# A change to a kernel

A Trainium2 kernel in raw Bass. Each change is traced through the code before it is run; then its result is given, and at the end why.

## The inputs

The reference program's inputs, by name, type and shape:

~~~text
x: float32 [6250, 256]
src: int32 [100000]
dst: int32 [100000]
L0_gnn_Wl1: float32 [256, 256]
L0_gnn_Wr1: float32 [256, 256]
L0_gnn_att1: float32 [4, 64]
L0_gnn_b1: float32 [256]
L0_gnn_Wl2: float32 [256, 256]
L0_gnn_Wr2: float32 [256, 256]
L0_gnn_att2: float32 [4, 64]
L0_gnn_b2: float32 [256]
L1_gnn_W: float32 [8, 256, 32]
L1_gnn_a: float32 [8, 64]
~~~

## The kernel

This version passes the check below. Parts that the changes do not touch are left out, as marked.

~~~python
from contextlib import ExitStack
import concourse.bass as bass
from concourse import mybir
P = 128
GI = 16
Q = 4
K4 = GI // Q
ATT0 = K4 - 1
D = 256
ROW = D + 8
WIN = 9 * GI - 1
BIG = 1e30
SLOPE = 0.2
EPS = 1e-5
ALU = mybir.AluOpType
ACT = mybir.ActivationFunctionType
AX = mybir.AxisListType
F32 = mybir.dt.float32
BF16 = mybir.dt.bfloat16
I32 = mybir.dt.int32
DVE = mybir.EngineType.DVE
PE = mybir.EngineType.PE
def sizes(n_nodes, n_edges):
    tiles = -(-n_nodes // P)
    chunks = n_edges // P + 1
    while (chunks + tiles - 1) % (2 * GI):
        chunks += 1
    return tiles, chunks, chunks + tiles - 1
def cut(n):
    blocks = next(b for b in range(1, n + 1) if n % b == 0 and n // b <= P)
    return blocks, n // blocks
def gnn_program(nc, x, src, dst, wl1, wr1, att1, b1, wl2, wr2, att2, b2, w_gat, a_gat, out):
    N = out.shape[0]
    CHUNKS = dst.shape[0]
    TILES = x.shape[0] // P
    ITEMS = CHUNKS + TILES - 1
    NG = ITEMS // GI
    NB, BS = cut(ITEMS)
    CB, CS = cut(CHUNKS)
    assert NG % 2 == 0 and NG >= 4 and N % P and TILES >= 4
    FB = 4
    LAST = N - (TILES - 1) * P
    tab = [nc.dram_tensor(f"table{l}", (TILES * P, ROW), F32, kind="Internal").ap() for l in range(3)]
    hx_dram = nc.dram_tensor("hx_dram", (TILES * P, D), F32, kind="Internal").ap()
    idx_dram = nc.dram_tensor("idx_dram", (NG, P, GI), I32, kind="Internal").ap()
    rel_dram = nc.dram_tensor("rel_dram", (ITEMS, P), BF16, kind="Internal").ap()
    key_dram = nc.dram_tensor("key_dram", (ITEMS * P + 2,), F32, kind="Internal").ap()
    flag_dram = nc.dram_tensor("flag_dram", (ITEMS, 4 * P), F32, kind="Internal").ap()
    with ExitStack() as ctx:
        def sb(name, shape, dt=F32):
            return ctx.enter_context(nc.sbuf_tensor(name, shape, dt))
        def psum(name, shape):
            return ctx.enter_context(nc.psum_tensor(name, shape, F32))
        def sem(name):
            return ctx.enter_context(nc.semaphore(name))
        x3 = sb("x3", [P, TILES, 3, D], BF16)
# ... lines 57 to 60 left out
        G = sb("gathered", [P, 2, GI, ROW])
# ... lines 62 to 64 left out
        ident = sb("ident", [P, P])
# ... lines 66 to 72 left out
        DT = sb("DT", [P, 2, GI * P], BF16)
# ... lines 74 to 78 left out
        reluT = sb("reluT", [P, 5, D])
# ... lines 80 to 98 left out
        g_at = [0]
        def in_g(*shape):
            words = 1
            for n in shape:
                words *= n
            a = G[:].rearrange("p b i r -> p (b i r)")[:, g_at[0]:g_at[0] + words]
            g_at[0] += words
            return a if len(shape) == 1 else a.rearrange("p (a c) -> p a c", a=shape[0])
        W = sb("W", [P, 2, 544])
        attb = sb("attb", [P, 2, D])
        bias = sb("bias", [P, D])
        ident_b = in_g(P // 2).bitcast(BF16)
        minus_b = in_g(P // 2).bitcast(BF16)
        hbuf = in_g(4, D)
        hT = in_g(2, D)
        zsum = in_g(2, 8)
        own = in_g(4, ROW)
        res = in_g(8, D)
        xr, r1, zs, ex = (res[:, 2 * n:2 * n + 2, :] for n in range(4))
        tmp = in_g(8, D)
        nd = in_g(6, 4 * TILES)
        att_pos = nd.rearrange("p s n -> p (s n)")[:, 0:D]
        small = in_g(32, 8).rearrange("p (s b) k -> p s b k", s=4)
        assert g_at[0] <= 2 * GI * ROW
        xls = sb("xls", [P, 2, ROW])
        pool_pad = sb("pool_pad", [P, 8])
        pZ = psum("pZ", [P, 2, 512])
        pS = psum("pS", [P, 4, 512])
        pL = psum("pL", [P, 512])
        pM = psum("pM", [P, 512])
        pX, pR = pS[:, 0:2], pS[:, 2:4]
        at = [0]
        def carve(words):
            a = acc_mem[:, at[0]:at[0] + words]
            at[0] += words
            assert at[0] <= acc_mem.shape[1]
            return a
# ... lines 136 to 145 left out
        KI = max(ITEMS, P)
# ... lines 147 to 167 left out
        w_in = sem("w_in")
# ... lines 169 to 178 left out
        xls_ready = sem("xls_ready")
        xr_ready = sem("xr_ready")
# ... lines 181 to 185 left out
        s3_step = sem("s3_step")
        p0_ready = sem("p0_ready")
        p1_ready = sem("p1_ready")
        sub1_done = sem("sub1_done")
        sub2_done = sem("sub2_done")
        self_z = sem("self_z")
        self_relu = sem("self_relu")
        self_scored = sem("self_scored")
        sum_ready = sem("sum_ready")
        merge_in = sem("merge_in")
        merge_exp = sem("merge_exp")
        node_step = sem("node_step")
        bias_step = sem("bias_step")
        stat_step = sem("stat_step")
# ... lines 200 to 202 left out
        o_ready = sem("o_ready")
# ... lines 204 to 209 left out
        acc_read = sem("acc_read")
# ... lines 211 to 221 left out
        att_ready = sem("att_ready")
# ... lines 223 to 247 left out
        def heads(l):
            return 8 if l == 2 else 4
        def landed_need(l, gh):
            return (gh + (l * (NG // 2) + 1)) * 16
        def tally():
            seen = []
            def of(signal):
                return next((c for c in seen if c[0] is signal), None)
            def up(signal, n=1):
                c = of(signal)
                if c is None:
                    c = [signal, 0]
                    seen.append(c)
                c[1] += n
                return c[1]
            def settle(eng, *signals):
                for signal in signals or [c[0] for c in seen]:
                    c = of(signal)
                    if c and c[1]:
                        eng.sem_inc(signal, -c[1])
                        c[1] = 0
            def state():
                return [c[1] for c in seen if c[1]]
# ... lines 271 to 284 left out
        def weighed(i, b, second, late):
            if i < GI // 2:
                return (b, i + GI // 2) if late else None
            return (1 - b, i - GI // 2) if second else None
        def take(eng, *counts):
            for signal, n in counts:
                if n:
                    eng.sem_inc(signal, -n)
        HALF = [(TILES + 1) // 2, TILES // 2]
        QUARTER = [(TILES + 3 - b) // 4 for b in range(4)]
        EIGHTH = [(TILES + 7 - b) // 8 for b in range(8)]
        def tiles(eng, *parts, ring=2, apart=0):
            deepest = max(lag for _, lag in parts)
            def step(j, bit):
                for f, lag in parts:
                    b = (bit - lag) % ring
                    h = j + (bit - lag - b) // ring
                    t = h * ring + b
                    if not static(j) or 0 <= t < TILES:
                        f(t, b, h)
            lead = max(1 + (deepest + ring - 1) // ring, apart // ring)
            for t in range(ring * lead):
                step(t // ring, t % ring)
            with eng.Fori(lead, TILES // ring) as j:
                for bit in range(ring):
                    step(j, bit)
            for t in range(TILES // ring * ring, TILES + deepest):
                step(t // ring, t % ring)
        def pair(t):
            return 1 if static(t) and t == TILES - 1 else 2
        def by_two(b, h):
            return b % 2, h * 4 + b // 2
        def by_four(b, h):
            return b % 4, h * 2 + b // 4
        def static(v):
            return isinstance(v, int)
        def per_h(ap, H):
            return ap[:, 0:GI * H].rearrange("p (h i) -> p i h", h=H)
        def by_turn(ap, H):
            return ap.rearrange("p (a h k) -> p a h k", a=Q, h=8)[:, :, 0:H, :]
        def heads_first(row):
            return row.rearrange("o (a h k) -> o h k a", a=Q, h=8)[:, 0:4]
        def in_turns(ap):
            return ap.rearrange("o h (k a) -> o h k a", a=Q)
        def relu_slot(i):
            return reluT[:, 4 if i % (2 * Q) == Q else i % Q, :]
        def part(t, n):
            return x3[:, bass.ds(t, 1), n, :].rearrange("p o c -> p (o c)")
        def att_column(q):
            return attpad[:, q, ATT0:ATT0 + 4 * K4].rearrange("p (h k) -> p h k", k=K4)[:, :, 0]
        def turned_block(k):
            return (pL, pM)[k // FB][:, k % FB * BS:(k % FB + 1) * BS]
        def z_slot(i):
            return pZ[:, i % 2, 0:D]
        @block.sync
        def _(sp):
# ... lines 341 to 364 left out
            def attention_blocks(l):
                att = (att1, att2)[l]
                with nc.allow_non_contiguous_dma(reason="256 attention weights as columns"):
                    for h in range(4):
                        r, q = h % 2, h // 2
                        sp.dma_start(attpad[r * 64:(r + 1) * 64, q, ATT0 + K4 * h:ATT0 + 1 + K4 * h],
                                     att[h:h + 1, :].rearrange("o c -> c o")).then_inc(att_in, 16)
            def rows(t):
                return bass.ds(t * P, P)
            def node_loads(l, *more):
# ... lines 375 to 390 left out
                def store(t, b, h):
                    T = t + l * TILES
                    if l == 3:
                        sp.wait_ge(h_ready, t + (2 * TILES + 1))
                        if static(t) and t == TILES - 1:
                            sp.dma_start(out[t * P:N, :], hbuf[0:LAST, b % 4, :]).then_inc(out_stored[b % 4], 16)
                        else:
                            sp.dma_start(out[rows(t), :], hbuf[:, b % 4, :]).then_inc(out_stored[b % 4], 16)
                        return
                    sp.wait_ge(xls_ready, T + 1)
                    sp.dma_start(tab[l][rows(t), :], xls[:, b % 2, :]).then_inc(stored[b % 2], 16)
                def keep(t, b, h):
                    sp.wait_ge(h_ready, t + (TILES + 1))
                    sp.dma_start(hx_dram[rows(t), :], hbuf[:, b % 4, :]).then_inc(hx_stored[b % 4], 16)
# ... lines 405 to 413 left out
            def group_loads(l):
                H = heads(l)
# ... lines 416 to 486 left out
        def _(pool):
# ... lines 488 to 496 left out
            for b in range(NB):
                for to, frm in ((g_dst, dst), (g_src, src)):
                    nc.gpsimd.indirect_dma_start(
                        out=to[:, b, :], out_offset=None, in_=frm,
                        in_offset=bass.IndirectOffsetOnAxis(ap=ki[0:BS, 0, b:b + 1], axis=0)).then_inc(pre_gather, 16)
            def carry_wait(word=0):
                nc.gpsimd.tensor_tensor(pool_pad[:, word:word + 1], zeros[:, 0:1], zeros[:, 0:1], ALU.add)
            def node_pool(l):
                def clear(t, b, h):
                    if not (static(t) and t == 0 and l == 1):
                        pool.wait_ge(acc_zero, t + (l - 1) * TILES)
                    pool.wait_ge(acc_read, t + ((l - 1) * TILES + 1))
                    carry_wait(1)
                    if l == 2:
                        nc.gpsimd.tensor_copy(s3[:, bass.ds(t, 1), :, :].rearrange("p o s c -> p (o s c)"),
                                              zeros[:, 0:1].to_broadcast([P, 3 * WIN])).then_inc(s3_zero, 1)
                    nc.gpsimd.tensor_copy(acc[:, bass.ds(t, 1), :].rearrange("p o r -> p (o r)"),
                                          zeros[:, 0:1].to_broadcast([P, ROW])).then_inc(acc_zero, 1)
                def rest(t, b, h):
                    if not (static(t) and t == 0):
                        pool.wait_ge(split_done, t)
                    pool.wait_ge(xr_ready, t + 1)
                    carry_wait(2)
                    nc.gpsimd.tensor_tensor(r1[:, b, :], xr[:, b, :], part(t, 0), ALU.subtract).then_inc(rest_done, 1)
                def low(t, b, h):
                    pool.wait_ge(middle_done, t + 1)
                    carry_wait(3)
                    nc.gpsimd.tensor_tensor(part(t, 2), r1[:, b, :], part(t, 1), ALU.subtract).then_inc(split_done, 1)
                def later_rest(t, b, h):
                    if not static(t) or t >= OWN:
                        rest(t, b, h)
                def later_low(t, b, h):
                    if not static(t) or t >= OWN:
                        low(t, b, h)
                def residual(t, b, h):
                    pool.wait_ge(res_in[b], (h + (l - 2) * EIGHTH[b] + 1) * 16)
                    pool.wait_ge(acc_read, t + ((l - 1) * TILES + 1))
                    nc.gpsimd.tensor_tensor(tmp[:, b, :], tmp[:, b, :], res[:, b, :], ALU.add).then_inc(sum_ready, 1)
                if l == 2:
                    pool.wait_ge(edge_done, 2)
                if l == 0:
                    tiles(pool, (later_low, 2), (later_rest, 1), apart=8)
                elif l == 1:
                    tiles(pool, (clear, 0))
                elif l == 2:
                    tiles(pool, (residual, 0), (clear, 0), ring=8)
                else:
                    tiles(pool, (residual, 0), ring=8)
                    return
                pool.wait_ge(mm_done, (l + 1) * TILES)
                if l == 0:
                    pool.wait_ge(split_done, TILES)
                if l < 2:
                    pool.wait_ge(self_ready, (l + 1) * TILES)
                if l > 0:
                    pool.wait_ge(h_ready, l * TILES)
                if l == 2:
                    for b in range(4):
                        pool.wait_ge(hx_stored[b], 16 * QUARTER[b])
                for b in range(2):
                    pool.wait_ge(stored[b], 16 * HALF[b] * (l + 1))
            def gathers(l):
                nc.gpsimd.sem_inc(slots_free, (2 * GI, 2 * GI - 7, 1)[l])
                def body(gh, b):
                    pool.wait_ge(idx_in[b], 16)
                    take(pool, (idx_in[b], 16))
                    for i in range(GI):
                        if l < 2 or i % 4 == 0:
                            pool.wait_ge(slots_free, 1)
                            take(pool, (slots_free, 1))
                        nc.gpsimd.indirect_dma_start(
                            out=G[:, b, i, :], out_offset=None, in_=tab[l],
                            in_offset=bass.IndirectOffsetOnAxis(ap=idx[:, b, i:i + 1], axis=0)).then_inc(landed[b][i], 16)
                pool.addr_align(256, max_nops=0)
                with pool.Fori(0, NG // 2) as j:
# ... lines 572 to 578 left out
        def _(act):
# ... lines 580 to 599 left out
            def node_act(l):
                def exponent(t, b, h):
                    act.wait_ge(o_ready, t + 1)
                    if not (static(t) and t < 2):
                        act.wait_ge(h_ready, t - 1)
                    nc.scalar.activation(ex[:, b, :], tmp[:, b, :], ACT.Exp).then_inc(elu_exp, 1)
                def normal(t, b, h):
                    act.wait_ge(var_ready, t + ((l - 2) * TILES + 1))
                    b4, h4 = by_four(b, h)
                    if not (static(t) and t < 4):
                        if l == 2:
                            act.wait_ge(h_turned, t + (l * TILES - 3))
                            act.wait_ge(hx_stored[b4], h4 * 16)
                        else:
                            act.wait_ge(out_stored[b4], h4 * 16)
                    nc.scalar.activation(hbuf[:, b4, :], tmp[:, b, :], ACT.Identity, scale=small[:, 3, b, 0:1],
                                         bias=small[:, 3, b, 1:2]).then_inc(h_ready, 1)
                def root(t, b, h):
                    if b % 2:
                        return
                    n = pair(t)
                    act.wait_ge(mean_ready, n)
                    take(act, (mean_ready, n))
                    nc.scalar.activation(small[:, 3, b:b + n, 2], small[:, 1, b:b + n, 1], ACT.Sqrt, bias=eps_col[:]).then_inc(std_ready, 1)
                def turned(t, b, h):
                    b, h = by_two(b, h) if l == 2 else (b, h)
                    act.wait_ge(h_turned, t + (l * TILES + 1))
                    if not (l == 0 and static(t) and t < 2):
                        act.wait_ge(mm_done, t + (l * TILES - 1))
                    nc.scalar.activation(hT[:, b, :], pZ[:, b, 0:D], ACT.Copy).then_inc(ht_ready, 1)
                def products(t, b, h):
                    T = t + l * TILES
# ... lines 632 to 644 left out
                    width = ROW if l == 2 else D + 4
                    nc.scalar.activation(xls[:, b, 0:width], pX[:, b, 0:width], ACT.Copy).then_inc(xls_ready, 1)
                    if l == 0:
                        nc.scalar.activation(xr[:, b, :], pR[:, b, 0:D], ACT.Copy)
                        nc.scalar.activation(part(t, 0), pR[:, b, 0:D], ACT.Copy).then_inc(xr_ready, 1)
                def middle(t, b, h):
                    act.wait_ge(rest_done, t + 1)
                    nc.scalar.activation(part(t, 1), r1[:, b, :], ACT.Copy).then_inc(middle_done, 1)
                def part0(t, b, h):
                    act.wait_ge(mm_done, t + (TILES + 1))
                    nc.scalar.activation(part(t, 0), pR[:, b, 0:D], ACT.Copy).then_inc(p0_ready, 1)
                def part1(t, b, h):
                    act.wait_ge(sub1_done, t + 1)
                    nc.scalar.activation(part(t, 1), pR[:, b, 0:D], ACT.Copy).then_inc(p1_ready, 1)
                def part2(t, b, h):
                    act.wait_ge(sub2_done, t + 1)
                    nc.scalar.activation(part(t, 2), pR[:, b, 0:D], ACT.Copy).then_inc(xr_ready, 1)
                def self_rise(t, b, h):
                    act.wait_ge(self_z, t + 1)
                    if not (static(t) and t < 2):
                        act.wait_ge(self_scored, t - 1)
                    nc.scalar.activation(reluT[:, b, :], pL[:, 0:D], ACT.Relu).then_inc(self_relu, 1)
                def merge(t, b, h):
                    late = EARLY - 1 if l == 1 else EARLY - 2
                    if static(t) and t in (0, late):
                        part = slice(0, 4 * EARLY) if t == 0 else slice(4 * EARLY, 4 * TILES)
                        act.wait_ge(merge_in, 2 * l - (1 if t == 0 else 0))
                        for k in range(2):
                            ins = nc.scalar.activation(nd[:, 3 + k, part], nd[:, 3 + k, part], ACT.Exp)
                        ins.then_inc(merge_exp, 1)
                if l == 0:
                    tiles(act, (turned, 0), (products, 1), (middle, 2), (indices, 0), apart=APART)
                elif l == 1:
                    tiles(act, (merge, 0), (part0, 3), (turned, 2), (products, 3), (part1, 3), (self_rise, 4), (exponent, 0), (part2, 3))
                elif l == 2:
                    tiles(act, (merge, 0), (normal, 6), (root, 4), (products, 7), (turned, 6), ring=8)
                else:
                    tiles(act, (normal, 6), (root, 4), ring=8)
            def edge_act(l):
                H = heads(l)
                def linear(r):
                    if l == 2:
                        nc.scalar.activation(per_h(lin, 8), G[:, r, :, D:ROW], ACT.Copy).then_inc(lin_ready, 1)
                    else:
                        nc.scalar.activation(by_turn(lin[:], 8), G[:, r, :, D:ROW].rearrange("p (k a) h -> p a h k", a=Q), ACT.Copy).then_inc(lin_ready, 1)
                up, settle, state = tally()
                def body(gh, b, first, second, late):
                    c = 1 - b
                    for i in range(GI):
# ... lines 694 to 699 left out
                        if second and i == 0:
                            act.wait_ge(logits_done, up(logits_done))
                            nc.scalar.activation(cT[:], pL[:, 0:P], ACT.Copy).then_inc(logits_ready, 1)
                            nc.scalar.activation(first_row[:, 0:1], DT[:, c, 0:1], ACT.Copy).then_inc(logits_copied, 1)
                        if second and i == 6:
                            act.wait_ge(dif_turned, up(dif_turned))
                            if l == 2:
                                nc.scalar.activation(G[:, c, :, D:ROW], per_h(pM[:, P:2 * P], H), ACT.Exp).then_inc(ex_ready, 1)
                            else:
                                nc.scalar.activation(G[:, c, :, D:D + H].rearrange("p (k a) h -> p a h k", a=Q), by_turn(pM[:, P:2 * P], H),
# ... lines 710 to 743 left out
        def _(pe):
# ... lines 745 to 752 left out
            def row_turn(bank, colf):
                for b in range(NB):
                    mm = nc.tensor.transpose(bank[0:1, b // FB, (b % FB) * BS:(b % FB + 1) * BS], colf(b), ident[0:BS, 0:BS])
                return mm
            def block_turn(tile):
                for k in range(NB):
                    mm = nc.tensor.transpose(turned_block(k), tile[:, k, :], ident[0:BS, 0:BS])
                return mm
            row_turn(pX, lambda b: kf[0:BS, b:b + 1]).then_inc(pre_pe, 1)
            pe.wait_ge(pre_act, 1)
            def indices(t, b, h):
                if static(t) and t == REL_TURNED:
                    pe.wait_ge(pre_v, PV_REL)
                    block_turn(rel).then_inc(pre_pe, 1)
                if static(t) and t == SRC_TURNED:
                    pe.wait_ge(pre_act, 2)
                    block_turn(srcf).then_inc(pre_pe, 1)
                if static(t) and t == LAST_TURNED:
                    pe.wait_ge(pre_v, PV_FLAG)
                    pe.wait_ge(pre_act, 3)
                    block_turn(lastf).then_inc(pre_pe, 1)
            def node_pe(l):
# ... lines 775 to 780 left out
                def turn_h(t, b, h):
                    T = t + l * TILES
                    if l == 0:
                        pe.wait_ge(h_in[b], (h + 1) * 16)
                    else:
                        pe.wait_ge(h_ready, t + ((l - 1) * TILES + 1))
                    if not (l == 0 and static(t) and t < 2):
                        pe.wait_ge(ht_ready, T - 1)
                    two = b % 2
                    for q in range(2):
                        mm = nc.tensor.transpose(pZ[:, two, q * P:(q + 1) * P], hbuf[:, b, q * P:(q + 1) * P], ident[:])
                    mm.then_inc(h_turned, 1)
                def products(t, b, h):
                    T = t + l * TILES
                    b = b % 2
                    pe.wait_ge(ht_ready, T + 1)
                    if not (l == 0 and static(t) and t < 2):
                        pe.wait_ge(xls_ready, T - 1)
                    if l < 2 and not (l == 0 and static(t) and t < 2):
                        pe.wait_ge(xr_ready, T - 1)
                    width = 272 if l == 2 else D + 4
                    for q in range(2):
                        mm = nc.tensor.matmul(pX[:, b, 0:width], hT[:, b, q * P:(q + 1) * P], W[:, q, 0:width],
                                              start=(q == 0), stop=(q == 1))
                    if l < 2:
                        for q in range(2):
                            mm = nc.tensor.matmul(pR[:, b, 0:D], hT[:, b, q * P:(q + 1) * P], W[:, q, D + 4:2 * D + 4],
                                                  start=(q == 0), stop=(q == 1))
                    mm.then_inc(mm_done, 1)
                def rest1(t, b, h):
                    pe.wait_ge(p0_ready, t + 1)
                    nc.tensor.matmul(pR[:, b, 0:D], minus_b, part(t, 0), start=False, stop=True,
                                     skip_group_check=True).then_inc(sub1_done, 1)
                def rest2(t, b, h):
                    pe.wait_ge(p1_ready, t + 1)
                    nc.tensor.matmul(pR[:, b, 0:D], minus_b, part(t, 1), start=False, stop=True,
                                     skip_group_check=True).then_inc(sub2_done, 1)
                def self_sum(t, b, h):
                    pe.wait_ge(xr_ready, t + (TILES + 1))
                    pe.wait_ge(xls_ready, t + (TILES + 1))
                    if not (static(t) and t == 0):
                        pe.wait_ge(self_relu, t)
                    for q in range(2):
                        half = slice(q * P, (q + 1) * P)
                        for n in range(3):
                            nc.tensor.matmul(pL[:, half], x3[:, bass.ds(t, 1), n, half].rearrange("p o c -> p (o c)"), ident_b,
                                             start=(n == 0), stop=False)
                        mm = nc.tensor.matmul(pL[:, half], xls[:, b, half], ident[:], is_transpose=True, start=False, stop=True)
                    mm.then_inc(self_z, 1)
                def self_score(t, b, h):
                    pe.wait_ge(self_relu, t + 1)
                    if static(t) and t == 0:
                        pe.wait_ge(att_ready, 2)
                    pe.wait_ge(self_ready, t + TILES)
                    for q in range(2):
                        mm = nc.tensor.matmul(pM[:, 0:4], reluT[:, b, q * P:(q + 1) * P], att_column(q), start=(q == 0), stop=(q == 1))
                    mm.then_inc(self_scored, 1)
                if l == 0:
                    tiles(pe, (turn_h, 0), (products, 1), (indices, 0), apart=APART)
                elif l == 1:
                    tiles(pe, (self_sum, 4), (rest1, 3), (products, 2), (rest2, 3), (self_score, 4), (turn_h, 1))
                else:
                    tiles(pe, (products, 1), (turn_h, 0), ring=4)
            def edge_pe(l):
                H = heads(l)
                if l != 1:
                    pe.wait_ge(split_done, TILES + l // 2)
                if l < 2:
                    pe.wait_ge(xr_ready, (l + 1) * TILES)
                    pe.wait_ge(self_ready, (l + 1) * TILES)
                    pe.wait_ge(att_ready, l + 1)
                up, settle, state = tally()
                settled = {3: wg_done, 4: added, 5: relu_done, 7: scan_done, 9: carry_ready, 10: dif_ready, 11: dt_ready, 12: fx_ready, 13: lin_ready,
# ... lines 854 to 859 left out
                    def load_tiles():
                        tk.extend(nc.values_load_multi_w_load_instructions(
                            t_row[0:1, bass.ds(k0 + len(tk), 4)], engines=(PE,), min_val=0, max_val=TILES - 1,
                            skip_runtime_bounds_check_because="t_k is a tile number by construction")[1])
# ... lines 864 to 889 left out
                    def scores(k, more):
                        pe.wait_ge(relu_done, up(relu_done, more))
                        for q in range(2):
                            for a in range(Q):
                                nc.tensor.matmul(pL[a * (P // Q):(a + 1) * (P // Q), 0:P], attpad[:, q, ATT0 - k:ATT0 - k + P // Q],
                                                 relu_slot(Q * k + a)[:, q * P:(q + 1) * P], start=(k == 0 and q == 0), stop=False)
# ... lines 896 to 951 left out
        def _(dve):
            v = nc.vector
            n_pre = [0]
            def pre(ins, mark=None):
                n_pre[0] += 1
                ins.then_inc(pre_v, 1)
                dve.wait_ge(pre_v, n_pre[0])
                assert mark is None or mark == n_pre[0], (mark, n_pre[0])
# ... lines 960 to 1024 left out
            def clear_sums():
                dve.wait_ge(pre_flag, 16)
                dve.wait_ge(pre_rel, 16)
                dve.wait_ge(pre_act, 4)
                pre(v.memset(acc_mem[:, 0:TILES * ROW], 0.0), PV_END)
            n_w = [0]
            def wlink(ins):
                n_w[0] += 1
                ins.then_inc(w_step, 1)
                dve.wait_ge(w_step, n_w[0])
            def column_sums(l, q, s):
                H = heads(l)
                o = D + 8 * s
                wtmp = tmp[:, 0, :] if l == 0 else wtmp1
                wlink(v.tensor_tensor(wtmp, W[:, q, 0:D], attb[:, s, :], ALU.mult))
                wlink(v.tensor_reduce(W[:, q, o:o + H], wtmp.rearrange("p (h c) -> p h c", h=H), AX.X, ALU.add))
                if l < 2:
                    wlink(v.tensor_scalar(W[:, q, o:o + H], W[:, q, o:o + H], SLOPE, None, ALU.mult))
            def first_weights():
                dve.wait_ge(w_in, W_IN[0])
                for q in range(2):
                    column_sums(0, q, 0)
                v.tensor_scalar(att_pos, attb[:, 0, :], 1.0 - SLOPE, None, ALU.mult).then_inc(w_ready, 1)
            def identities():
                v.tensor_copy(ident_b, ident[:])
                v.tensor_scalar(minus_b, ident[:], -1.0, None, ALU.mult).then_inc(w_ready, 1)
            def scale_attention(l):
                dve.wait_ge(att_in, 64 * (l + 1))
                v.tensor_scalar(attpad[:], attpad[:], 1.0 - SLOPE, None, ALU.mult).then_inc(att_ready, 1)
            def node_dve(l):
                H = heads(l - 1)
                HT = H * TILES
# ... lines 1057 to 1059 left out
                def dlink(ins):
                    n_den[0] += 1
                    ins.then_inc(den_step, 1)
                    dve.wait_ge(den_step, n_den[0])
# ... lines 1064 to 1085 left out
                def hv(ap):
                    return ap.rearrange("p (h c) -> p h c", h=H)
                def of_tile(ap, t):
                    return ap[:, bass.ds(t, 1), :].rearrange("p o h -> p (o h)").unsqueeze(2).to_broadcast([P, H, D // H])
                def combine(t, b, h):
                    merged(t, b, h)
                    if static(t) and t == EARLY - 1:
                        denominators(slice(EARLY, TILES), 1)
                def merged_two(t, b, h):
# ... lines 1095 to 1098 left out
                    def by_head(ap):
                        return ap.rearrange("p n (h c) -> p n h c", h=H)
                    def spread_heads(ap):
                        return ap[:, bass.ds(t, n), :].unsqueeze(3).to_broadcast([P, n, H, D // H])
# ... lines 1103 to 1105 left out
                    if l == 3:
                        v.tensor_tensor(by_head(tmp[:, of, :]), by_head(num), spread_heads(rd), ALU.mult).then_inc(acc_read, n)
                    else:
                        b4, h4 = by_four(b, h)
# ... lines 1110 to 1113 left out
                        v.tensor_tensor(mine, mine, spread_heads(wx), ALU.mult)
                        v.tensor_tensor(by_head(tmp[:, of, :]), by_head(num), spread_heads(wn), ALU.mult).then_inc(node_step, n)
                        dve.wait_ge(node_step, t + ((l - 1) * TILES + n))
                        v.tensor_tensor(tmp[:, of, :], tmp[:, of, :], rows, ALU.add).then_inc(bias_step, n)
                        dve.wait_ge(bias_step, t + n)
                        v.tensor_tensor(tmp[:, of, :], tmp[:, of, :], bias[:].unsqueeze(1).to_broadcast([P, n, D]), ALU.add).then_inc(acc_read, n)
                    if static(t) and t == EARLY - 2:
                        denominators(slice(EARLY, TILES), 1)
                def merged(t, b, h):
# ... lines 1123 to 1128 left out
                    if l == 3:
                        v.tensor_tensor(hv(to), hv(num), of_tile(rd, t), ALU.mult).then_inc(acc_read, 1)
                        return
                    dve.wait_ge(own_in[b], (h + (l - 1) * (HALF[b] if b < 2 else 0) + 1) * 16)
                    v.tensor_tensor(hv(own[:, b, 0:D]), hv(own[:, b, 0:D]), of_tile(wx, t), ALU.mult)
                    v.tensor_tensor(hv(to), hv(num), of_tile(wn, t), ALU.mult).then_inc(node_step, 1)
                    dve.wait_ge(node_step, t + ((l - 1) * TILES + 1))
                    v.tensor_tensor(to, to, own[:, b, 0:D], ALU.add).then_inc(acc_read, 1)
                    if l == 1:
                        dve.wait_ge(acc_read, t + 1)
                        v.tensor_tensor(to, to, bias[:], ALU.add).then_inc(o_ready, 1)
                        if static(t) and t == 2:
                            scale_attention(1)
                def stats(t, b, h):
                    dve.wait_ge(sum_ready, t + ((l - 2) * TILES + 1))
                    if not (static(t) and t < 8):
                        dve.wait_ge(h_ready, t + ((l - 1) * TILES - 7))
                    v.bn_stats(small[:, 0, b, 0:6], tmp[:, b, :]).then_inc(stat_step, 1)
                    dve.wait_ge(stat_step, 1)
                    v.bn_aggr(small[:, 1, b, 0:2], small[:, 0, b, 0:6]).then_inc(mean_ready, 1)
                    take(dve, (stat_step, 1))
                def finish(t, b, h):
                    if b % 2:
                        return
                    n = pair(t)
                    dve.wait_ge(std_ready, 1)
                    take(dve, (std_ready, 1))
                    to = small[:, 3, b:b + n, :]
                    v.reciprocal(to[:, :, 0], to[:, :, 2]).then_inc(rstd_step, 1)
                    dve.wait_ge(rstd_step, 1)
                    take(dve, (rstd_step, 1))
                    v.scalar_tensor_tensor(to[:, :, 1], small[:, 1, b:b + n, 0], -1.0, to[:, :, 0], ALU.mult, ALU.mult).then_inc(var_ready, n)
                def elu(t, b, h):
                    dve.wait_ge(elu_exp, t + 1)
                    if not (static(t) and t < 2):
                        dve.wait_ge(h_turned, t + (l * TILES - 1))
                    v.tensor_scalar(ex[:, b, :], ex[:, b, :], 1.0, -1.0, ALU.min, ALU.add).then_inc(elu_step, 1)
                    dve.wait_ge(elu_step, t + 1)
                    v.scalar_tensor_tensor(hbuf[:, b, :], tmp[:, b, :], 0.0, ex[:, b, :], ALU.max, ALU.add).then_inc(h_ready, 1)
                def self_add(t, b, h):
                    dve.wait_ge(self_scored, t + 1)
                    dve.wait_ge(xls_ready, t + (TILES + 1))
                    mine = selfs[:, bass.ds(t, 1), :].rearrange("p o h -> p (o h)")
                    v.tensor_tensor(mine, pM[:, 0:4], mine, ALU.add).then_inc(self_ready, 1)
                def self_score(t, b, h):
                    T = t
                    dve.wait_ge(xls_ready, T + 1)
                    dve.wait_ge(xr_ready, T + 1)
                    z = zs[:, b, :]
                    v.tensor_tensor(z, xls[:, b, 0:D], xr[:, b, :], ALU.add).then_inc(self_step, 1)
                    dve.wait_ge(self_step, T * 3 + 1)
                    v.scalar_tensor_tensor(z, z, 0.0, att_pos, ALU.max, ALU.mult).then_inc(self_step, 1)
                    dve.wait_ge(self_step, T * 3 + 2)
                    v.tensor_reduce(zsum[:, b, 0:4], z.rearrange("p (h c) -> p h c", h=4), AX.X, ALU.add).then_inc(self_step, 1)
                    dve.wait_ge(self_step, T * 3 + 3)
                    v.tensor_tensor(selfs[:, bass.ds(t, 1), :].rearrange("p o h -> p (o h)"), zsum[:, b, 0:4], xls[:, b, D:D + 4],
                                    ALU.add).then_inc(self_ready, 1)
                def own_rest(t, b, h):
                    if static(t) and t < OWN:
                        if t > 1:
                            dve.wait_ge(split_done, t - 1)
                        v.tensor_tensor(r1[:, b, :], xr[:, b, :], part(t, 0), ALU.subtract).then_inc(rest_done, 1)
                def own_low(t, b, h):
                    if static(t) and t < OWN:
                        dve.wait_ge(middle_done, t + 1)
                        v.tensor_tensor(part(t, 2), r1[:, b, :], part(t, 1), ALU.subtract).then_inc(split_done, 1)
                if l == 1:
                    identities()
                if l > 0:
                    denominators(slice(0, EARLY), 0)
                if l == 0:
                    tiles(dve, (self_score, 0), (own_low, 2), (own_rest, 0), (indices, 0), apart=APART)
                elif l == 1:
                    tiles(dve, (combine, 0), (elu, 1), (self_add, 4))
                else:
                    tiles(dve, (finish, 6), (merged_two, 0), (stats, 4), ring=8)
                if l == 2:
                    def rows_of(n):
                        return s3[:, :, n, GI - 1:WIN].rearrange("p t (h i) -> p t h i", i=GI)[:, :, :, 0]
                    def slink(ins, n):
                        ins.then_inc(s3_step, 1)
                        dve.wait_ge(s3_step, n)
                    dve.wait_ge(xls_ready, 3 * TILES)
                    dve.wait_ge(s3_zero, TILES)
                    slink(v.tensor_copy(rows_of(0), s_all), 1)
# ... lines 1214 to 1217 left out
            def edge_dve(l):
                H = heads(l)
                RW = H * (GI + 1)
                HG = P
                def by_head(row):
                    return row[0:1, 0:RW].rearrange("o (h k) -> o h k", h=H)
# ... lines 1224 to 1227 left out
                def spread(b):
                    dve.wait_ge(relb_in[b], 16)
                    v.tensor_scalar(DT[:, b, :], DT[:, b, :], iota_part[:, 0:1], None, ALU.is_equal).then_inc(dt_ready, 1)
                    take(dve, (relb_in[b], 16))
                spread(0)
                if l == 0:
                    clear_sums()
                    dve.wait_ge(xr_ready, TILES)
                    dve.wait_ge(xls_ready, TILES)
                    pre(v.tensor_copy(pS[:, :, IOTA:IOTA + P], iota_row[:].unsqueeze(1).to_broadcast([P, 4, P])))
# ... lines 1238 to 1243 left out
                    def load_tiles(n):
                        tq.update(zip(range(n, n + 4), nc.values_load_multi_w_load_instructions(
                            t_row[0:1, bass.ds(k0 + (n - 3 * GI // 2 - 4), 4)], engines=(DVE,), min_val=0, max_val=TILES - 1,
                            skip_runtime_bounds_check_because="t_k is a tile number by construction")[1]))
                    def acc_at(n):
                        return acc[:, bass.ds(tq[n], 1), :].rearrange("p o r -> p (o r)")
                    def link(ins):
                        up(dve_link)
                        ins.then_inc(dve_link, 1)
                    def linked():
                        if up(dve_link, 0):
                            dve.wait_ge(dve_link, up(dve_link, 0))
                    def add(n):
                        dve.wait_ge(seg_done, up(seg_done))
                        linked()
                        link(v.tensor_tensor(acc_at(n), acc_at(n), pS[:, n % 4, 0:ROW], ALU.add))
# ... lines 1260 to 1361 left out
PV_CMP, PV_COL, PV_REL, PV_FLAG, PV_END = 7, 12, 23, 29, 30
OWN = 6
REL_TURNED, REL_COPIED, REL_STORED = OWN + 11, OWN + 11, OWN + 12
SRC_TURNED, SRC_COPIED, SHIFTED = OWN + 13, OWN + 13, OWN + 16
FLAGS = OWN + 18
FLAGS_STORED, LAST_TURNED, LAST_COPIED = FLAGS + 11, FLAGS + 10, FLAGS + 10
APART = FLAGS + 12
W_IN = [48, 112, 192]
W_STEPS = [6, 12, 20]
EARLY = 4
IOTA = 288
def kernel(**inputs):
# ... lines 1374 to 1379 left out
    tiles, chunks, _ = sizes(n, e)
# ... lines 1381 to 1391 left out
    aps = [nc.dram_tensor(f"in_{k}", a.shape, mybir.dt.from_np(a.dtype), kind="ExternalInput").ap() for k, a in arrays.items()]
    out = nc.dram_tensor("out_0", (n, D), F32, kind="ExternalOutput").ap()
# ... lines 1394 to 1397 left out
~~~

## The check

Each version is built for the chip and then run in the instruction-level simulator with its race detector on. The run must end, and the outputs must be finite and agree with the reference within bounds. A version can fail by a data race, a semaphore race, a deadlock, NaN or inf, wrong values, a read of memory that it has not written, or a refusal by the build. The simulator fills memory that was never written with NaN and refuses most reads of bytes that still belong to an earlier tile.

## Change 1, to the kernel above

~~~diff
--- before.py
+++ after.py
@@ -107,7 +107,6 @@
         W = sb("W", [P, 2, 544])
         attb = sb("attb", [P, 2, D])
         bias = sb("bias", [P, D])
-        ident_b = in_g(P // 2).bitcast(BF16)
         minus_b = in_g(P // 2).bitcast(BF16)
         hbuf = in_g(4, D)
         hT = in_g(2, D)
@@ -117,7 +116,7 @@
         xr, r1, zs, ex = (res[:, 2 * n:2 * n + 2, :] for n in range(4))
         tmp = in_g(8, D)
         nd = in_g(6, 4 * TILES)
-        att_pos = nd.rearrange("p s n -> p (s n)")[:, 0:D]
+        att_pos = tmp[:, 7, :]
         small = in_g(32, 8).rearrange("p (s b) k -> p s b k", s=4)
         assert g_at[0] <= 2 * GI * ROW
         xls = sb("xls", [P, 2, ROW])
@@ -189,8 +188,6 @@
         sub1_done = sem("sub1_done")
         sub2_done = sem("sub2_done")
         self_z = sem("self_z")
-        self_relu = sem("self_relu")
-        self_scored = sem("self_scored")
         sum_ready = sem("sum_ready")
         merge_in = sem("merge_in")
         merge_exp = sem("merge_exp")
@@ -532,12 +529,23 @@
                     pool.wait_ge(res_in[b], (h + (l - 2) * EIGHTH[b] + 1) * 16)
                     pool.wait_ge(acc_read, t + ((l - 1) * TILES + 1))
                     nc.gpsimd.tensor_tensor(tmp[:, b, :], tmp[:, b, :], res[:, b, :], ALU.add).then_inc(sum_ready, 1)
+                def biased(t, b, h):
+                    pool.wait_ge(acc_read, t + 1)
+                    nc.gpsimd.tensor_tensor(tmp[:, b, :], tmp[:, b, :], bias[:], ALU.add).then_inc(o_ready, 1)
+                def self_sum(t, b, h):
+                    pool.wait_ge(p0_ready, t + 1)
+                    pool.wait_ge(xls_ready, t + (TILES + 1))
+                    if not (static(t) and t < 2):
+                        pool.wait_ge(self_ready, t + (TILES - 1))
+                    nc.gpsimd.tensor_tensor(zs[:, b, :], xls[:, b, 0:D], xr[:, b, :], ALU.add).then_inc(self_z, 1)
+                if l == 1:
+                    pool.wait_ge(w_in, W_IN[1])
                 if l == 2:
                     pool.wait_ge(edge_done, 2)
                 if l == 0:
                     tiles(pool, (later_low, 2), (later_rest, 1), apart=8)
                 elif l == 1:
-                    tiles(pool, (clear, 0))
+                    tiles(pool, (biased, 0), (clear, 0), (self_sum, 4))
                 elif l == 2:
                     tiles(pool, (residual, 0), (clear, 0), ring=8)
                 else:
@@ -548,6 +556,8 @@
                     pool.wait_ge(split_done, TILES)
                 if l < 2:
                     pool.wait_ge(self_ready, (l + 1) * TILES)
+                if l == 1:
+                    pool.wait_ge(sub2_done, TILES)
                 if l > 0:
                     pool.wait_ge(h_ready, l * TILES)
                 if l == 2:
@@ -652,6 +662,9 @@
                     nc.scalar.activation(part(t, 1), r1[:, b, :], ACT.Copy).then_inc(middle_done, 1)
                 def part0(t, b, h):
                     act.wait_ge(mm_done, t + (TILES + 1))
+                    if not (static(t) and t < 2):
+                        act.wait_ge(self_z, t - 1)
+                    nc.scalar.activation(xr[:, b, :], pR[:, b, 0:D], ACT.Copy)
                     nc.scalar.activation(part(t, 0), pR[:, b, 0:D], ACT.Copy).then_inc(p0_ready, 1)
                 def part1(t, b, h):
                     act.wait_ge(sub1_done, t + 1)
@@ -659,11 +672,6 @@
                 def part2(t, b, h):
                     act.wait_ge(sub2_done, t + 1)
                     nc.scalar.activation(part(t, 2), pR[:, b, 0:D], ACT.Copy).then_inc(xr_ready, 1)
-                def self_rise(t, b, h):
-                    act.wait_ge(self_z, t + 1)
-                    if not (static(t) and t < 2):
-                        act.wait_ge(self_scored, t - 1)
-                    nc.scalar.activation(reluT[:, b, :], pL[:, 0:D], ACT.Relu).then_inc(self_relu, 1)
                 def merge(t, b, h):
                     late = EARLY - 1 if l == 1 else EARLY - 2
                     if static(t) and t in (0, late):
@@ -675,7 +683,7 @@
                 if l == 0:
                     tiles(act, (turned, 0), (products, 1), (middle, 2), (indices, 0), apart=APART)
                 elif l == 1:
-                    tiles(act, (merge, 0), (part0, 3), (turned, 2), (products, 3), (part1, 3), (self_rise, 4), (exponent, 0), (part2, 3))
+                    tiles(act, (merge, 0), (part0, 3), (turned, 2), (products, 3), (part1, 3), (exponent, 0), (part2, 3))
                 elif l == 2:
                     tiles(act, (merge, 0), (normal, 6), (root, 4), (products, 7), (turned, 6), ring=8)
                 else:
@@ -815,30 +823,10 @@
                     pe.wait_ge(p1_ready, t + 1)
                     nc.tensor.matmul(pR[:, b, 0:D], minus_b, part(t, 1), start=False, stop=True,
                                      skip_group_check=True).then_inc(sub2_done, 1)
-                def self_sum(t, b, h):
-                    pe.wait_ge(xr_ready, t + (TILES + 1))
-                    pe.wait_ge(xls_ready, t + (TILES + 1))
-                    if not (static(t) and t == 0):
-                        pe.wait_ge(self_relu, t)
-                    for q in range(2):
-                        half = slice(q * P, (q + 1) * P)
-                        for n in range(3):
-                            nc.tensor.matmul(pL[:, half], x3[:, bass.ds(t, 1), n, half].rearrange("p o c -> p (o c)"), ident_b,
-                                             start=(n == 0), stop=False)
-                        mm = nc.tensor.matmul(pL[:, half], xls[:, b, half], ident[:], is_transpose=True, start=False, stop=True)
-                    mm.then_inc(self_z, 1)
-                def self_score(t, b, h):
-                    pe.wait_ge(self_relu, t + 1)
-                    if static(t) and t == 0:
-                        pe.wait_ge(att_ready, 2)
-                    pe.wait_ge(self_ready, t + TILES)
-                    for q in range(2):
-                        mm = nc.tensor.matmul(pM[:, 0:4], reluT[:, b, q * P:(q + 1) * P], att_column(q), start=(q == 0), stop=(q == 1))
-                    mm.then_inc(self_scored, 1)
                 if l == 0:
                     tiles(pe, (turn_h, 0), (products, 1), (indices, 0), apart=APART)
                 elif l == 1:
-                    tiles(pe, (self_sum, 4), (rest1, 3), (products, 2), (rest2, 3), (self_score, 4), (turn_h, 1))
+                    tiles(pe, (rest1, 3), (products, 2), (rest2, 3), (turn_h, 1))
                 else:
                     tiles(pe, (products, 1), (turn_h, 0), ring=4)
             def edge_pe(l):
@@ -1046,7 +1034,7 @@
                     column_sums(0, q, 0)
                 v.tensor_scalar(att_pos, attb[:, 0, :], 1.0 - SLOPE, None, ALU.mult).then_inc(w_ready, 1)
             def identities():
-                v.tensor_copy(ident_b, ident[:])
+                v.tensor_scalar(att_pos, attb[:, 0, :], 1.0 - SLOPE, None, ALU.mult)
                 v.tensor_scalar(minus_b, ident[:], -1.0, None, ALU.mult).then_inc(w_ready, 1)
             def scale_attention(l):
                 dve.wait_ge(att_in, 64 * (l + 1))
@@ -1135,8 +1123,6 @@
                     dve.wait_ge(node_step, t + ((l - 1) * TILES + 1))
                     v.tensor_tensor(to, to, own[:, b, 0:D], ALU.add).then_inc(acc_read, 1)
                     if l == 1:
-                        dve.wait_ge(acc_read, t + 1)
-                        v.tensor_tensor(to, to, bias[:], ALU.add).then_inc(o_ready, 1)
                         if static(t) and t == 2:
                             scale_attention(1)
                 def stats(t, b, h):
@@ -1166,10 +1152,15 @@
                     dve.wait_ge(elu_step, t + 1)
                     v.scalar_tensor_tensor(hbuf[:, b, :], tmp[:, b, :], 0.0, ex[:, b, :], ALU.max, ALU.add).then_inc(h_ready, 1)
                 def self_add(t, b, h):
-                    dve.wait_ge(self_scored, t + 1)
+                    dve.wait_ge(self_z, t + 1)
+                    z = zs[:, b, :]
+                    v.scalar_tensor_tensor(z, z, 0.0, att_pos, ALU.max, ALU.mult).then_inc(self_step, 1)
+                    dve.wait_ge(self_step, t * 2 + (3 * TILES + 1))
+                    v.tensor_reduce(zsum[:, b, 0:4], z.rearrange("p (h c) -> p h c", h=4), AX.X, ALU.add).then_inc(self_step, 1)
+                    dve.wait_ge(self_step, t * 2 + (3 * TILES + 2))
                     dve.wait_ge(xls_ready, t + (TILES + 1))
                     mine = selfs[:, bass.ds(t, 1), :].rearrange("p o h -> p (o h)")
-                    v.tensor_tensor(mine, pM[:, 0:4], mine, ALU.add).then_inc(self_ready, 1)
+                    v.tensor_tensor(mine, zsum[:, b, 0:4], mine, ALU.add).then_inc(self_ready, 1)
                 def self_score(t, b, h):
                     T = t
                     dve.wait_ge(xls_ready, T + 1)
@@ -1199,7 +1190,7 @@
                 if l == 0:
                     tiles(dve, (self_score, 0), (own_low, 2), (own_rest, 0), (indices, 0), apart=APART)
                 elif l == 1:
-                    tiles(dve, (combine, 0), (elu, 1), (self_add, 4))
+                    tiles(dve, (combine, 0), (elu, 1), (self_add, 5))
                 else:
                     tiles(dve, (finish, 6), (merged_two, 0), (stats, 4), ring=8)
                 if l == 2:
~~~

### Trace

1. The diff in order.
   - `ident_b` goes, so every later `in_g` piece moves down 64 words.
   - `att_pos` moves from `nd` to `tmp[:, 7, :]`.
   - `self_relu` and `self_scored` go.
   - Pool gains `biased` and `self_sum` in layer 1, with waits on `w_in` and, at the end, `sub2_done`.
   - ACT `part0` also writes `xr[:, b]`, and `self_rise` goes.
   - PE loses `self_sum` and `self_score`.
   - `identities` writes `att_pos` in place of `ident_b`.
   - `merged` loses the bias add.
   - `self_add` computes the score on DVE with `zs`, `zsum` and `self_step`, at lag 5.

2. Space. The words before `tmp` are 64 + 1024 + 512 + 16 + 1056 + 2048 = 4720. Slot 7 is 6512 to 6767, and `nd` begins at 6768. The region total shrinks by 64 words, so its assert holds.

3. Is `tmp[:, 7, :]` free in layers 0 and 1? In layer 0 the printed use of `tmp` is `wtmp = tmp[:, 0, :]`. In layer 1 the ring is 2, so the printed writers touch slots 0 and 1. Residual loads over eight slots belong to layers 2 and 3. `nd` holds denominators in layer 1, which explains the move. Parts of `indices` are unseen, and nothing printed collides.

4. `identities` now writes into buffer 1 of `G`, slots 8 and 9 ((6512 - 4224)/264 = 8.67), whereas `minus_b` lies in buffer 0. Could last-group gathered rows still be read there? `NG` is even, so the last group uses buffer 1. The visible DVE `add(n)` does `dve.wait_ge(seg_done, up(seg_done))` for each item, so the last items' PE sums are complete before DVE enters the node phase. The rest of `edge_dve` is unseen; `denominators` also writes `nd` in buffer 1 right afterwards.

5. Does `att_pos` hold the right value in layer 1? It needs att2 in `attb[:, 0, :]`. `column_sums(l, q, s)` uses `attb[:, s, :]` with the layer's attention, and `W_IN[1]` = 112 adds four DMAs (64) to the first three, consistent with two weights, att2 and b1. The load code is unseen. The factor `1.0 - SLOPE` matches what `scale_attention` puts in `attpad`, and the slope part is already in `selfs`, as before.

6. `att_pos` has no increment of its own. The next DVE instruction increments `w_ready`, and `denominators` then follows with its `dlink` waits on later DVE completions. The Trainium skill's VectorE page warns that a same-engine read after write needs a semaphore. The DVE queue is FIFO, and repeated waits on later DVE increments (`node_step`, `elu_step`) stand between the write and `self_add` five steps later. The hazard is covered.

7. `biased`: DVE writes `to`, then increments `acc_read`; Pool waits `acc_read >= t + 1`, adds the bias in place, increments `o_ready`. ACT `exponent` waits `o_ready >= t + 1`, and DVE `elu` waits `elu_exp`. Who rewrites `tmp[:, b]`? `combine(t)` at DVE step t, after `elu(t-2)` at step t-1, which waited on the exponent of t-2, hence on `biased(t-2)`. `bias` itself: `pool.wait_ge(w_in, W_IN[1])`. Could b2 overwrite it early? The load's gate is unseen, but the old bias add also came after `acc_read` and before `o_ready`, so a gate that protected it protects the Pool read as well.

8. `xr`. `part0(t)` waits `self_z >= t - 1`, meaning Pool finished tile t-2, the same slot. The plain copy precedes the `p0_ready` copy on ACT's FIFO, so `p0_ready >= t + 1` covers it, and `rest1` cannot change `pR` before both reads. `xr` therefore holds the full fp32 value.

9. `zs` and `xls`. Pool tile t waits `self_ready >= t + TILES - 1`, so `self_add(t-2)` is done with `zs[b]`. It reads `xls` after `xls_ready >= t + TILES + 1`. The rewrite is ACT `products(t+2)`, whose waits are in the left-out lines; any gate on `self_z` or `self_ready` still means this read is finished, and a gate on a removed name would need an edit. Not decidable further from print.

10. `self_step`. Layer 0 ends at 3·TILES. Tile 0 waits 3T+1 then 3T+2; tile 1 waits 3T+3 and 3T+4; tile t gives 2t+1 and 2t+2. The counts agree. `zsum` to `mine` is ordered by the second wait, and ACT's share of `selfs` by `xls_ready`.

11. Deadlock? At step s the orders are:
   - DVE: combine(s), elu(s-1), self_add(s-5).
   - Pool: biased(s), clear(s), self_sum(s-4).
   - ACT: merge(s), part0(s-3), turned(s-2), products(s-3), part1(s-3), exponent(s), part2(s-3).
   - PE: rest1(s-3), products(s-2), rest2(s-3), turn_h(s-1).

   At s = 5 `self_add(0)` needs Pool step 4, which needs `p0_ready` and `xls_ready` of tile 0 from ACT step 3, which needs PE products(0) at step 2. ACT part0(2) at s = 5 needs self_z(0), Pool step 4. A middle tile t: part0(t) at step t+3 needs Pool self_sum(t-2) at step t+2, which needs self_add(t-4) at DVE step t+1. If ACT products(t) waits for self_ready of t-2, that is DVE step t+3, whose elu(t+2) needs ACT exponent of step t+2. All dependencies go backward or follow combine → biased → exponent within a step. No cycle appears.

12. Loop ends. DVE lag 5: lead is 1 + (5+1)//2 = 4, so t = 0..7 are static; in `Fori` at j = 4, bit 0, b = 1, h = 1, tile 3. The tail runs to TILES + 4, giving self_add(TILES-1). ACT lead falls to 3, six static steps, still containing merge at t = 3. `EARLY - 1` and `t == 2` remain static on DVE.

13. Waits lost with the blocks. PE's `att_ready >= 2` went with `self_score`; `edge_pe` waits `att_ready, l + 1`. `reluT`, `pL` and `pM` lose node uses only. For the gathers that overwrite `G`, the last DVE reads are covered by `self_ready` 2·TILES, ACT's and Pool's by it and `h_ready`, and PE's `minus_b` reads by the new `sub2_done`.

14. Operands: the Pool adds read and write SBUF only, as the skill's PSUM page demands of GpSimd, and use static slots, as `residual` does without `carry_wait`.

15. The forecast is a pass. The riskiest new access is Pool's read of `xr` and `xls` while ACT moves two tiles ahead; `act.wait_ge(self_z, t - 1)` closes the first, and the unseen gate in ACT `products` carries the second. The remaining doubt is in left-out lines.

Verdict before the run: it passes the check (chance of passing: 77 in 100).

### Result

The version passed the check. It also gave the right result on a Trainium2 chip.

## Why change 1 passed

A near version failed with a data race:

~~~text
RaceCondition: Single-core race (core 0)
WRITE(gathered) without proper synchronization with prior op READ(gathered) which is PE instruction #10290, but this WRITE is only synchronized with PE instructions through #10288. The current op is SDMA packets on SWDGE queue 0 (qPoolDynamic) engines 0,1,2,3,4,5,6,7,8,9,10,11,12,13,14,15 (#848 on engine 0).
Prior Instruction I-11135 :  PE Matmult wait:S[p1_ready]>=49 out=[dt.float32@pS_set+1024:[[2048, 128], [1, 256]]] in=[dt.bfloat16@x3_set+37120:[[37632, 128], [1, 256]], dt.bfloat16@gathered_set:[[16896, 128], [1, 128]]] start_tensor_calc=False stop_tensor_calc=True tile_size=(128, 128) tile_position=(0, 0)  update:S[sub2_done]++1
[cut]
~~~

From that version to this one:

~~~diff
--- before.py
+++ after.py
@@ -557,4 +557,6 @@
                 if l < 2:
                     pool.wait_ge(self_ready, (l + 1) * TILES)
+                if l == 1:
+                    pool.wait_ge(sub2_done, TILES)
                 if l > 0:
                     pool.wait_ge(h_ready, l * TILES)
~~~

The place most likely to break was the reuse of `G` after layer 1. `minus_b` lives in it, and Pool's next gathers overwrite it. The last PE reader is `rest2(TILES-1)`, which ends with `.then_inc(sub2_done, 1)`.

In the passing kernel before the change, Pool's `self_ready` wait covered that read: `self_add` waited `self_scored`, behind it stood `self_relu` and `self_z`, PE's `self_sum` waited `xr_ready`, and `part2` gave that only after `sub2_done`. Now `self_ready` hangs on Pool's `self_z`, which for its tile waits `p0_ready`, given before `rest1` and `rest2`, and `xls_ready`, which ACT gives before `part1` and so before `rest2`. `mm_done` covers `products`, not `rest2`.

The added `pool.wait_ge(sub2_done, TILES)` restores the order. The near version differs only by those two lines. Its message names the pair: an SWDGE write to `gathered` against PE `I-11135`, which waits `p1_ready` >= 49 and updates `sub2_done`. That is `rest2` at t = 48, reading 128 bf16 at the start of `gathered_set`, where `minus_b` now lies. The write was ordered only through PE #10288, the read is #10290.

The rule comes from the message and the code: a gather may overwrite bytes that another engine reads only after a wait that covers their last reader on that engine.

The trace in hindsight. Step 13 decided it: PE's `minus_b` reads are covered "by the new `sub2_done`". It did not set out how removing `self_sum` cut the old chain, and step 15 ranked `xr` and `xls` as riskier.

Step 12 is false in "ACT lead falls to 3": with deepest lag 4 the lead was already 1 + (4+1)//2 = 3, and with lag 3 it is 1 + (3+1)//2 = 3.

Step 11 is false in "All dependencies go backward or follow combine → biased → exponent within a step": `part0` → `rest1` → `part1` → `rest2` → `part2`, ACT `turned` → PE `products`, and `elu` → `turn_h` also run within one step. Each engine's order agrees with them, so its conclusion that no cycle appears stands.

Steps 3, 4, 5, 7, 9 and 10 rest partly on left-out lines: `indices`, `edge_dve`, the weight loads, the gate on `bias`, the waits in ACT `products`, and ACT's share of `selfs`. The pass settles these doubts for the simulator, and the chip also gave the right result.

To carry over. When a change removes an engine's work from a chain of waits, list the earlier reads on that engine which the chain also covered, and check that the overwriting gather still waits for the last of them.
